# A change to a kernel

A Trainium2 kernel in raw Bass. Each change is traced through the code before it is run; then its result is given, and at the end why.

## The inputs

From the reference program:

~~~python
kernel_name = 'mk_seq_preln_d1_jaxref_r8_cdaf72'
_drawn_inputs = setup_inputs
def setup_inputs(seed: int=0):
    np.random.seed(seed)
    _w = jnp.asarray
    def _L0_attn_setup():
        import jax, jax.numpy as jnp
        import numpy as np
        E = 128
        H = 16
        HD = E // H
        MAX_REL = 20
        key = jax.random.key(seed)
        ks = jax.random.split(key, 12)
        B, S = (4, 128)
        def lin_w(k):
            return jax.random.normal(k, (E, E), dtype=jnp.float32) * (1.0 / np.sqrt(E))
        return {'hidden_states': jax.random.normal(ks[0], (B, S, E), dtype=jnp.float32), 'Wq': lin_w(ks[1]), 'bq': jnp.zeros((E,), jnp.float32), 'Wk': lin_w(ks[2]), 'bk': jnp.zeros((E,), jnp.float32), 'Wv': lin_w(ks[3]), 'bv': jnp.zeros((E,), jnp.float32), 'Wo': lin_w(ks[4]), 'bo': jnp.zeros((E,), jnp.float32), 'rel_k': jax.random.uniform(ks[5], (2 * MAX_REL + 1, HD), jnp.float32, -0.24, 0.24), 'rel_v': jax.random.uniform(ks[6], (2 * MAX_REL + 1, HD), jnp.float32, -0.24, 0.24)}
    _L0_attn_in = _L0_attn_setup()
    def _L0_ffn_setup():
        import jax, jax.numpy as jnp
        import numpy as np
        DIM = 128
        HIDDEN = 384
        SCALE = 1.0 / 127.0
        def _dequant(w_int, dtype):
            return w_int.astype(dtype) * jnp.asarray(SCALE, dtype)
        key = jax.random.key(seed)
        k_x, k_g, k_u, k_d = jax.random.split(key, 4)
        x = jax.random.normal(k_x, (4, 256, DIM), dtype=jnp.float32)
        w_gate = jax.random.randint(k_g, (HIDDEN, DIM), -127, 128, dtype=jnp.int32)
        w_up = jax.random.randint(k_u, (HIDDEN, DIM), -127, 128, dtype=jnp.int32)
        w_down = jax.random.randint(k_d, (DIM, HIDDEN), -127, 128, dtype=jnp.int32)
        return {'x': x, 'w_gate': w_gate, 'w_up': w_up, 'w_down': w_down}
    _L0_ffn_in = _L0_ffn_setup()
    _d = {'L0_attn_hidden_states': _L0_attn_in['hidden_states'], 'L0_attn_Wq': _L0_attn_in['Wq'], 'L0_attn_bq': _L0_attn_in['bq'], 'L0_attn_Wk': _L0_attn_in['Wk'], 'L0_attn_bk': _L0_attn_in['bk'], 'L0_attn_Wv': _L0_attn_in['Wv'], 'L0_attn_bv': _L0_attn_in['bv'], 'L0_attn_Wo': _L0_attn_in['Wo'], 'L0_attn_bo': _L0_attn_in['bo'], 'L0_attn_rel_k': _L0_attn_in['rel_k'], 'L0_attn_rel_v': _L0_attn_in['rel_v'], 'L0_ffn_w_gate': _L0_ffn_in['w_gate'], 'L0_ffn_w_up': _L0_ffn_in['w_up'], 'L0_ffn_w_down': _L0_ffn_in['w_down']}
    _x0 = _d['L0_attn_hidden_states']
    _d['L0_attn_hidden_states'] = jax.random.normal(jax.random.fold_in(jax.random.key(seed), 1), (16, 512, 128), dtype=_x0.dtype)
    del _x0
    return _d
def setup_inputs(seed=0):
    import zlib
    import numpy as np
    out = dict(_drawn_inputs(seed))
    spreads = {'L0_attn_bq': (0.0, 0.53),
     'L0_attn_bk': (0.0, 0.8),
     'L0_attn_bv': (0.0, 0.1),
     'L0_attn_bo': (0.0, 0.1)}
    factors = {'L0_attn_rel_k': 2.784}
    for name, (base, spread) in spreads.items():
        noise = np.random.default_rng([zlib.crc32(name.encode()), seed]).standard_normal(out[name].shape)
        drawn = base * np.exp(spread * noise) if base else spread * noise
        out[name] = jnp.asarray(drawn.astype(out[name].dtype))
    for name, factor in factors.items():
        out[name] = (out[name] * factor).astype(out[name].dtype)
    return out
~~~

## The kernel

This version passes the check below. Parts that the changes do not touch are left out, as marked.

~~~python
from contextlib import ExitStack
import numpy as np
import concourse.bass as bass
from concourse import mybir
F32 = mybir.dt.float32
BF16 = mybir.dt.bfloat16
I32 = mybir.dt.int32
ALU = mybir.AluOpType
ACT = mybir.ActivationFunctionType
AX_X = mybir.AxisListType.X
P = 128
B, S, E = 16, 512, 128
H, HD = 16, 8
REL = 20
NREL = 2 * REL + 1
T = S // P
U = B * T
F = 384
FC = F // P
# ... lines 20 to 24 left out
GROW = 96
DROW = GROW + 3
ROWS = DROW + 3
HG = 8
NG = H // HG
SUB = T * NG
QB = 16
# ... lines 32 to 34 left out
V16 = 16
# ... lines 36 to 38 left out
EXT_0 = 176
EXT = 2 * EXT_0 + 1
VW = 2 * T * H * V16
VGW = VW + 4 * T * H
def bc(ap, axis, n):
    ap = ap.unsqueeze(axis)
    shape = list(ap.shape)
    shape[axis] = n
    return ap.to_broadcast(shape)
class At:
# ... lines 49 to 51 left out
    def plus(self, n):
        return At(self.it, self.c + n, self.per, self.total)
    def count(self, each=1, extra=0):
        return self.it * (self.per * each) + (self.c * each + extra)
    def even(self, n):
        return self.it * (self.per // (2 * n)) + self.c // (2 * n)
    def exists(self):
        return not self.fixed or 0 <= self.it * self.per + self.c < self.total
    def since(self, n):
        return not self.fixed or self.it * self.per + self.c >= n
# ... lines 62 to 69 left out
class Memory:
    def __init__(self, nc, ctx):
        self.nc, self.ctx = nc, ctx
    def sb(self, name, shape, dt=F32):
        return self.ctx.enter_context(self.nc.sbuf_tensor(name, shape, dt))
    def ps(self, name, shape, dt=F32):
        return self.ctx.enter_context(self.nc.psum_tensor(name, shape, dt))
    def sem(self, name):
        return self.ctx.enter_context(self.nc.semaphore(name))
def setup_constants(nc, m, k, d):
# ... lines 80 to 86 left out
    bvb, rvb = m.sb("su_bvb", [P, P]), m.sb("su_rvb", [P, 2, HD])
    rkd = m.sb("su_rkd", [P, NREL])
# ... lines 89 to 97 stand in the diff
    toeplitz_k(k["zlo"][:, :], ZLO_W, 1 - QB - ZLO_0)
    toeplitz_k(k["zhi"][:, :], ZHI_W, 1 - QB - ZHI_0)
# ... lines 100 to 109 left out
    with nc.Block() as block:
# ... lines 111 to 115 left out
        def _(pool):
            n = 0
            def link(ins):
                nonlocal n
                n += 1
                ins.then_inc(s_id, 1)
                pool.wait_ge(s_id, n)
# ... lines 123 to 130 left out
            for b in range(WR):
                w = k["wmask"][b * WB * HD:(b + 1) * WB * HD, :]
                link(nc.gpsimd.affine_select(out=w, in_=ones[b * WB * HD:(b + 1) * WB * HD, 0:WB], compare_op=ALU.is_ge, fill=0.0,
                                             base=-HD * (WB - 1), pattern=[[HD, WB]], channel_multiplier=1))
# ... lines 135 to 140 stand in the diff
            def link(ins):
                nonlocal n
# ... lines 143 to 148 stand in the diff
            link(nc.vector.tensor_scalar(k["zhi"][:, :], k["zhi"][:, :], rkj[:, 1:2], None, ALU.subtract))
            for name, nq, side in (("tvd", P, 0), ("tvm", CW, 0), ("tvp", CW, 1)):
# ... lines 151 to 157 left out
            link(nc.vector.tensor_reduce(hm[:, :], k["ident"][:, :].rearrange("p (d h) -> p h d", h=H), AX_X, ALU.add))
            link(nc.vector.tensor_scalar(rkd[:, :], rkc[:, :], rkc[:, 0:1], None, ALU.subtract))
            link(nc.vector.tensor_scalar(k["relend"][:, :], hm[:, :], rkd[:, NREL - 1:NREL], None, ALU.mult))
            for i in range(2):
                link(nc.vector.tensor_tensor(k["relbd"][:, i, :].rearrange("p (h r) -> p h r", h=H),
                                             bc(rkd[:, 1 + REL * i:1 + REL * (i + 1)], 1, H),
                                             bc(hm[:, :], 2, REL), ALU.mult))
            link(nc.vector.tensor_reduce(k["red"][:, :, 0:HD],
                                         k["ident"][:, :].rearrange("p (b j d) -> p b d j", b=WR, d=HD), AX_X, ALU.add))
            for dst, src in ((k["wg"][:, :], wgi[:, :]), (k["wu"][:, :], wui[:, :]), (k["wd"][:, :, :], wdi[:, :, :])):
# ... lines 168 to 173 stand in the diff
    link(ins)
    nc.vector.memset(tmp["gap"][:, :], 0.0)
# ... lines 176 to 183 stand in the diff
    return ins
def stage_project(nc, m, k, d):
    X = [m.sb(f"a_x{p}", [P, T, E]) for p in range(2)]
    xn = m.sb("a_xn", [P, T, E])
# ... lines 188 to 194 stand in the diff
    tmp = {"st": m.sb("a_st", [P, T, 6]), "mv": m.sb("a_mv", [P, T, 2]), "std": m.sb("a_std", [P, T]),
           "rstd": m.sb("a_rstd", [P, T]), "gap": m.sb("a_gap", [P, 1])}
# ... lines 197 to 207 stand in the diff
    with nc.Block() as block:
        @block.sync
        def _(sp):
            def load_x(at):
                sp.dma_start(X[at.c % 2][:, :, :],
                             d["x"][bass.ds(at.count(), 1)].rearrange("o (t p) e -> p (o t) e", p=P)).then_inc(x_in[at.c % 2], 16)
            load_x(at0(0))
# ... lines 215 to 222 stand in the diff
                for part, slots in Q_SLOT.items():
                    sp.dma_start(dsts[0][:, slots[0]:slots[-1] + 1, :],
                                 bc(PARTS[p][:, 0, part, :], 1, len(slots))).then_inc(out[p], 16)
                sp.dma_start(d["qf"][bass.ds(at.count(), 1)].rearrange("o p t -> p (o t)"), QF[p][:, 0, :]).then_inc(out[p], 16)
                sp.wait_ge(s["ksplit"], at.count(1, 1))
# ... lines 228 to 233 left out
            for p in range(2):
                sp.wait_ge(out[p], 16 * NOUT * B // 2)
        @block.tensor
        def _(pe):
            def transposes(at):
                pe.wait_ge(s["xn"], at.count(1, 1))
                if at.since(1):
                    pe.wait_ge(s["xTs"], at.count())
# ... lines 242 to 297 stand in the diff
            def step(at):
                if at.plus(1).exists():
                    rows(at.plus(1))
# ... lines 301 to 306 stand in the diff
                if at.since(1):
                    pool.wait_ge(s["ksplit"], at.count())
                nc.gpsimd.tensor_tensor(kr[:, :], QF[p][:, 1, :], PARTS[p][:, 1, 0, :], ALU.subtract)
# ... lines 310 to 324 stand in the diff
                    done += 1
# ... lines 326 to 377 stand in the diff
    XT = m.sb("b_xt", [P, NQ4 * P])
    XN = [m.sb(f"b_xn{p}", [P, E]) for p in range(2)]
# ... lines 380 to 385 left out
    SC = [m.ps(f"b_s{p}", [P, 2, S]) for p in range(2)]
# ... lines 387 to 389 left out
    names = ("init", "a_ready", "a_used", "s_ready", "p_ready", "w_ready", "w_masked", "pv_ready", "xt_ready", "rd",
             "mp_ready", "mt_ready", "mt_copied", "xtt_ready", "norm", "m_out", "m_in", "xo_out0", "xo_out1",
# ... lines 392 to 398 stand in the diff
    def at0(c):
# ... lines 400 to 405 stand in the diff
            def load_kq(at):
                p = (at.c // T) % 2
# ... lines 408 to 411 left out
            def load_v(at):
                p = (at.c // T) % 2
                sp.dma_start(VG[p][:, :], d["vg"][bass.ds(at.it * 2 + at.c // T, 1)].rearrange("o p c -> (o p) c")).then_inc(v_in[p], 16)
            def load_qd(at):
# ... lines 416 to 423 stand in the diff
                sp.wait_ge(s["m_out"], at.count(16, 16))
# ... lines 425 to 431 stand in the diff
            load_kq(at0(T))
            load_v(at0(T))
            guard_rows(at0(0))
            def unit(at):
                if at.since(1):
                    sp.wait_ge(s["s_ready"], at.count(SUB))
# ... lines 438 to 450 left out
            for u in (U - 2, U - 1):
                sp.wait_ge(s["norm"], u + 1)
                sp.dma_start(d["xo"][u], XN[u % 2][:, :]).then_inc(xo_out[u % 2], 16)
            for p in range(2):
# ... lines 455 to 463 stand in the diff
                v = QD[p][:, :, :].rearrange("p h (b j) -> p (h b) j", j=QB)
                nc.gpsimd.tensor_tensor(v, v, bc(k["qmask"][:, :], 1, H * P // QB), ALU.mult).then_inc(s["qd_masked"], 1)
            run(pool, unit, PER, U)
        @block.tensor
        def _(pe):
            def row_scores(at, heads):
                p, i = (at.c // T) % 2, at.c % T
                if at.c % T == 0 and heads[0] == 0:
                    pe.wait_ge(kq_in[p], (at.even(T) + 1) * (16 * NKQ))
                for h in heads:
                    if at.since(1) or h >= 2:
                        pe.wait_ge(s["a_used"], at.count(H, h - 1))
                    nc.tensor.matmul(PA[h % 2][:, :], Q[p][0:GROW, h, i * P:(i + 1) * P], K[p][0:GROW, h, :],
                                     start=True, stop=True).then_inc(s["a_ready"], 1)
            def scores(at, c):
# ... lines 479 to 485 left out
                for hh in range(HG):
# ... lines 487 to 493 left out
                    else:
                        ins = nc.tensor.matmul(out[:, hh // 4, (hh % 4) * P:(hh % 4 + 1) * P], lhs,
                                               Q[p][0:rows, h, i * P:(i + 1) * P],
                                               start=hh % 4 == 0, stop=True, skip_group_check=True)
# ... lines 498 to 505 stand in the diff
                        ins = nc.tensor.matmul(o, z[:, x0:x0 + P], QD[at.c % 2][:, HG * g:HG * g + HG, b * QB:(b + 1) * QB],
                                               start=False, stop=True, skip_group_check=True)
                ins.then_inc(s["s_ready"], 1)
            def value_products(at, t):
# ... lines 510 to 516 left out
                for g in range(H // NQ4):
                    for a in range(NQ4):
                        h = NQ4 * a + g
                        nc.tensor.matmul(PV[32 * a:32 * a + V16, g * P:(g + 1) * P], v[:, 0 if t <= i else 1, t, h, :],
                                         PR[at.c % 2][:, t, h, :], start=(t == 0 and g == 0), stop=True,
                                         skip_group_check=True)
# ... lines 523 to 548 left out
            def output_transposes(at):
                pe.wait_ge(s["xt_ready"], at.count(1, 1))
                for g in range(NQ4):
# ... lines 552 to 567 stand in the diff
                        if c == 1:
# ... lines 569 to 588 left out
                    if c == 5:
# ... lines 590 to 595 stand in the diff
            pe.wait_ge(s["norm"], U - 1)
# ... lines 597 to 602 left out
        def _(act):
            def exponentials(at, c):
# ... lines 605 to 609 left out
                if window(t, i):
                    src = SC[c % 2][:, :, :].rearrange("p c (h q) -> p c h q", h=HG)
                    out = out.rearrange("p h (c q) -> p c h q", c=2)
                else:
                    src = SC[c % 2][:, :, :].rearrange("p c (h q) -> p (c h) q", q=P)
# ... lines 615 to 633 left out
            run(act, unit, PER, U)
# ... lines 635 to 644 stand in the diff
                for h in heads:
                    dve.wait_ge(s["a_ready"], at.count(H, h + 1))
                    nc.vector.reduce_max(MX[at.c % 2][:, h:h + 1], PA[h % 2][:, :], AX_X).then_inc(s["a_used"], 1)
            def link(at, n, ins):
                ins.then_inc(s["dv"], 1)
                dve.wait_ge(s["dv"], at.count(MCH - 1, n))
# ... lines 651 to 673 left out
            def normalise(at):
                dve.wait_ge(s["xtt_ready"], at.count(1, 1))
                v = MI[:, :].rearrange("p (n c) -> p n c", c=32)
                nc.vector.reciprocal(RD[:, :], v[:, :, HD]).then_inc(s["rd"], 1)
                dve.wait_ge(s["rd"], at.count(1, 1))
                if at.since(2):
                    dve.wait_ge(xo_out[at.c % 2], at.even(1) * 16)
                xn = XN[at.c % 2][:, :].rearrange("p (a g d) -> p g a d", a=NQ4, d=HD)
                nc.vector.tensor_tensor(xn, MI[:, :].rearrange("p (g a c) -> p g a c", g=NQ4, a=NQ4)[:, :, :, 0:HD],
                                        bc(RD[:, :].rearrange("p (g a) -> p g a", g=NQ4), 3, HD), ALU.mult).then_inc(s["norm"], 1)
# ... lines 684 to 686 left out
            def unit(at):
                before = at.plus(-1)
# ... lines 689 to 701 stand in the diff
            keep_values(end, 1)
            normalise(end)
def stage_output(nc, m, k, d):
    XA, X, X1 = ([m.sb(f"c_{n}{p}", [P, T, E]) for p in range(2)] for n in ("xa", "x", "x1"))
    XNT = [m.sb(f"c_xnT{p}", [P, S]) for p in range(2)]
    xn, fin, aT = m.sb("c_xn", [P, T, E]), m.sb("c_fin", [P, T, E]), m.sb("c_aT", [P, S])
# ... lines 708 to 720 stand in the diff
        @block.sync
        def _(sp):
            def load(at):
                p = at.c % 2
                sp.dma_start(XA[p][:, :, :], d["xo"][bass.ds(at.count(T), T)].rearrange("t p e -> p t e")).then_inc(x_in[p], 16)
                sp.dma_start(X[p][:, :, :], d["x"][bass.ds(at.count(), 1)].rearrange("o (t p) e -> p (o t) e", p=P)).then_inc(x_in[p], 16)
            load(at0(0))
            load(at0(1))
            def step(at):
                if at.plus(2).exists():
                    sp.wait_ge(s["x1"], at.count(1, 1))
                    load(at.plus(2))
                sp.wait_ge(s["fin"], at.count(1, 1))
                sp.dma_start(d["out"][bass.ds(at.count(), 1)].rearrange("o (t p) e -> p (o t) e", p=P), fin[:, :, :]).then_inc(s["out"], 16)
            run(sp, step, 2, B)
# ... lines 736 to 755 stand in the diff
                for t in range(T):
                    ins = nc.tensor.matmul(py[:, t * P:(t + 1) * P], aT[:, t * P:(t + 1) * P], k["wo"][:, :], start=True, stop=True)
# ... lines 758 to 830 stand in the diff
                    dve.wait_ge(s["fin"], at.count(1, -1))
                dve.wait_ge(s["y"], at.count(1, 1))
# ... lines 833 to 844 stand in the diff
                if at.since(1):
                    dve.wait_ge(s["down"], at.count())
                nc.vector.tensor_tensor(hh[:, c, :], sg[:, c, :], PU[(at.c * FC + c) % 2][:, :], ALU.mult).then_inc(s["hid"], 1)
            residual(at0(0))
# ... lines 849 to 859 stand in the diff
                nc.vector.tensor_tensor(fin[:, :, :], po[:, :].rearrange("p (t e) -> p t e", t=T), X1[at.c % 2][:, :, :], ALU.add).then_inc(s["fin"], 1)
            run(dve, step, 2, B)
def program(nc, d):
# ... lines 863 to 866 left out
    with ExitStack() as keep:
        m = Memory(nc, keep)
        k = {"ident": m.sb("ident", [P, P]), "qmask": m.sb("qmask", [P, QB]), "wmask": m.sb("wmask", [P, WB]),
             "red": m.sb("red", [P, WR, V16]), "zlo": m.sb("zlo", [P, ZLO_W]), "zhi": m.sb("zhi", [P, ZHI_W]),
             "tvd": m.sb("tvd", [P, P * HD]), "tvm": m.sb("tvm", [P, CW * HD]), "tvp": m.sb("tvp", [P, CW * HD]),
# ... lines 872 to 878 stand in the diff
def kernel(**inputs):
# ... lines 880 to 886 left out
    arrays = {
# ... lines 888 to 892 left out
        "rkj": np.tile(rel_k[[0, NREL - 1]].T, (QB, 1)),
# ... lines 894 to 903 left out
~~~

## The check

Each version is built for the chip and then run in the instruction-level simulator with its race detector on. The run must end, and the outputs must be finite and agree with the reference within bounds. A version can fail by a data race, a semaphore race, a deadlock, NaN or inf, wrong values, a read of memory that it has not written, or a refusal by the build. The simulator fills memory that was never written with NaN and refuses most reads of bytes that still belong to an earlier tile.

## Change 1, to the kernel above

~~~diff
--- before.py
+++ after.py
@@ -89,9 +89,8 @@
     hm = m.sb("su_hm", [P, H])
     loads = []
     def toeplitz_k(dst, width, first):
-        for jr in range(QB):
-            src = d["rkx"][:, EXT_0 + first + jr:EXT_0 + first + jr + width]
-            loads.append((dst[jr * HD:(jr + 1) * HD, :], src))
+        src = bass.AP(d["rkx"].tensor, EXT_0 + first, [[1, QB], [EXT, HD], [1, width]])
+        loads.append((dst, src))
     def toeplitz_v(dst, nq, first):
         src = bass.AP(d["rvx"].tensor, (EXT_0 + first) * HD, [[HD, P], [1, nq * HD]])
         loads.append((dst, src))
@@ -135,6 +134,8 @@
                 link(nc.gpsimd.affine_select(out=w, in_=w, compare_op=ALU.is_ge, fill=0.0,
                                              base=HD * WB - 1, pattern=[[-HD, WB]], channel_multiplier=-1))
             link(nc.gpsimd.memset(k["red"][:, :, :], 0.0))
+            for p in range(2):
+                nc.gpsimd.memset(k["q"][p][:, :, :], 0.0)
         @block.vector
         def _(dve):
             n = 0
@@ -143,6 +144,11 @@
                 n += 1
                 ins.then_inc(s_v, 1)
                 dve.wait_ge(s_v, n)
+            for p in range(2):
+                nc.vector.memset(k["k"][p][0:GROW, :, :], 0.0)
+                nc.vector.memset(k["k"][p][GROW:P, :, :], 1.0)
+                link(nc.vector.memset(k["vg"][p][:, 0:VW], 0.0))
+                nc.vector.memset(k["vg"][p][:, 0:VW].rearrange("p (n c) -> p n c", c=V16)[:, :, HD:HD + 1], 1.0)
             dve.wait_ge(s_ld, 16 * len(loads))
             dve.wait_ge(s_id, 5 + 2 * WR + 1)
             link(nc.vector.tensor_scalar(k["zlo"][:, :], k["zlo"][:, :], rkj[:, 0:1], None, ALU.subtract))
@@ -168,6 +174,7 @@
                 link(nc.vector.tensor_copy(dst, src))
                 link(nc.vector.tensor_scalar(dst, dst, float(np.float32(1.0 / 127.0)), None, ALU.mult))
             link(nc.vector.memset(k["eps"][:, :], EPS))
+            link(nc.vector.memset(k["root"][:, :], -0.5))
 def layernorm_statistics(nc, x, tmp, link, s_var):
     for t in range(T):
         ins = nc.vector.bn_stats(tmp["st"][:, t, :], x[:, t, :])
@@ -176,8 +183,12 @@
     for t in range(T):
         ins = nc.vector.bn_aggr(tmp["mv"][:, t, :], tmp["st"][:, t, :])
     ins.then_inc(s_var, 1)
-def layernorm_rows(nc, x, xn, tmp, link):
-    link(nc.vector.reciprocal(tmp["rstd"][:, :], tmp["std"][:, :]))
+def inverse_deviation(nc, pool, k, tmp, at, s_var, s_eps, s_rstd):
+    pool.wait_ge(s_var, at.count(1, 1))
+    nc.gpsimd.tensor_tensor(tmp["std"][:, :], tmp["mv"][:, :, 1], k["eps"][:, 0:1].to_broadcast([P, T]), ALU.add).then_inc(s_eps, 1)
+    pool.wait_ge(s_eps, at.count(1, 1))
+    nc.gpsimd.tensor_tensor(tmp["rstd"][:, :], tmp["std"][:, :], k["root"][:, 0:1].to_broadcast([P, T]), ALU.pow).then_inc(s_rstd, 1)
+def layernorm_rows(nc, x, xn, tmp):
     for t in range(T):
         ins = nc.vector.tensor_scalar(xn[:, t, :], x[:, t, :], tmp["mv"][:, t, 0:1], tmp["rstd"][:, t:t + 1],
                                       ALU.subtract, ALU.mult)
@@ -188,7 +199,7 @@
     xnT = m.sb("a_xnT", [P, S])
     QF = [m.sb(f"a_qf{p}", [P, 2, S]) for p in range(2)]
     PARTS = [m.sb(f"a_parts{p}", [P, 2, 3, S], BF16) for p in range(2)]
-    VT = [m.sb(f"a_vt{p}", [P, VGW]) for p in range(2)]
+    VT = k["vg"]
     qr, kr = m.sb("a_qr", [P, S]), m.sb("a_kr", [P, S])
     db, dr = m.sb("a_db", [P, 3, T * H], BF16), m.sb("a_dr", [P, T * H])
     gr = m.sb("a_gr", [P, 2, T, H])
@@ -197,11 +208,11 @@
     pT, pq, pk, pv = (m.ps(f"a_p{n}", [P, S]) for n in "tqkv")
     pd = m.ps("a_pd", [P, T * H])
     pr = [m.ps(f"a_pr{n}", [P, S]) for n in range(2)]
-    names = ("x_in0", "x_in1", "var", "std", "xn", "xT", "xTs", "proj", "fevac", "qsplit", "ksplit", "vevac", "ends",
-             "dsplit", "rel", "relmax", "vdone", "out0", "out1", "dv", "pl", "vinit")
+    names = ("x_in0", "x_in1", "var", "eps", "rstd", "xn", "xT", "xTs", "proj", "fevac", "qsplit", "ksplit", "vevac",
+             "ends", "dsplit", "rel", "relmax", "vdone", "out0", "out1", "dv", "stats", "pl")
     s = {n: m.sem("a_s_" + n) for n in names}
     x_in, out = ([s[f"{n}{p}"] for p in range(2)] for n in ("x_in", "out"))
-    NLINK = 1 + 1 + 2 + 3 + 1
+    NLINK = 2 + 3 + 1
     NOUT = 3 + 4 + 1 + 1
     def at0(c):
         return At(0, c, 2, B)
@@ -215,8 +226,8 @@
             load_x(at0(1))
             def step(at):
                 p = at.c % 2
-                sp.wait_ge(s["xn"], at.count(1, 1))
                 if at.plus(2).exists():
+                    sp.wait_ge(s["xn"], at.count(1, 1))
                     load_x(at.plus(2))
                 dsts = [d[n][bass.ds(at.count(), 1)].rearrange("o s p t -> p (o s) t") for n in ("qop", "kop")]
                 sp.wait_ge(s["qsplit"], at.count(1, 1))
@@ -242,56 +253,63 @@
                 for t in range(T):
                     ins = nc.tensor.transpose(pT[:, t * P:(t + 1) * P], xn[:, t, :], k["ident"][:, :])
                 ins.then_inc(s["xT"], 1)
-            def projections(at):
-                pe.wait_ge(s["xTs"], at.count(1, 1))
-                if at.since(1):
-                    pe.wait_ge(s["fevac"], at.count())
+            def project(at, n):
+                if n == 0:
+                    pe.wait_ge(s["xTs"], at.count(1, 1))
+                    if at.since(1):
+                        pe.wait_ge(s["fevac"], at.count())
+                if n < 2:
+                    nc.tensor.matmul((pq, pk)[n][:, :], k[("wq", "wk")[n]][:, :], xnT[:, :],
+                                     start=True, stop=True).then_inc(s["proj"], 1)
+                    return
+                if at.since(1):
                     pe.wait_ge(s["vevac"], at.count())
-                nc.tensor.matmul(pq[:, :], k["wq"][:, :], xnT[:, :], start=True, stop=True)
-                nc.tensor.matmul(pk[:, :], k["wk"][:, :], xnT[:, :], start=True, stop=True)
                 for t in range(T):
                     ins = nc.tensor.matmul(pv[:, t * P:(t + 1) * P], xnT[:, t * P:(t + 1) * P], k["wv"][:, :],
                                            start=True, stop=True)
                 ins.then_inc(s["proj"], 1)
-            def relative_terms(at):
-                p = at.c % 2
+            def ends(at):
                 pe.wait_ge(s["fevac"], at.count(1, 1))
                 if at.since(1):
                     pe.wait_ge(s["dsplit"], at.count())
                 for t in range(T):
-                    ins = nc.tensor.matmul(pd[:, t * H:(t + 1) * H], QF[p][:, 0, t * P:(t + 1) * P], k["relend"][:, :],
-                                           start=True, stop=True)
+                    ins = nc.tensor.matmul(pd[:, t * H:(t + 1) * H], QF[at.c % 2][:, 0, t * P:(t + 1) * P],
+                                           k["relend"][:, :], start=True, stop=True)
                 ins.then_inc(s["ends"], 1)
-                for t in range(T):
+            def relative_terms(at, t):
+                for i in range(2):
                     if t or at.since(1):
-                        pe.wait_ge(s["relmax"], at.count(T, t))
-                    for i in range(2):
-                        ins = nc.tensor.matmul(pr[i][:, 0:H * REL], PARTS[p][:, 0, 0, t * P:(t + 1) * P],
-                                               k["relbd"][:, i, :], start=True, stop=True)
-                    ins.then_inc(s["rel"], 1)
+                        pe.wait_ge(s["relmax"], at.count(2 * T, 2 * t + i - 1))
+                    nc.tensor.matmul(pr[i][:, 0:H * REL], PARTS[at.c % 2][:, 0, 0, t * P:(t + 1) * P],
+                                     k["relbd"][:, i, :], start=True, stop=True).then_inc(s["rel"], 1)
             transposes(at0(0))
-            projections(at0(0))
+            for n in range(3):
+                project(at0(0), n)
             def step(at):
-                if at.plus(1).exists():
-                    transposes(at.plus(1))
-                    projections(at.plus(1))
-                relative_terms(at)
+                after = at.plus(1)
+                ends(at)
+                relative_terms(at, 0)
+                if after.exists():
+                    transposes(after)
+                for t in range(1, T):
+                    relative_terms(at, t)
+                    if after.exists():
+                        project(after, t - 1)
             run(pe, step, 2, B)
         @block.scalar
         def _(act):
             def rows(at):
                 p = at.c % 2
-                act.wait_ge(s["var"], at.count(1, 1))
-                nc.scalar.activation(tmp["std"][:, :], tmp["mv"][:, :, 1], ACT.Sqrt, bias=k["eps"][:, 0:1]).then_inc(s["std"], 1)
                 act.wait_ge(s["xT"], at.count(1, 1))
                 if at.since(1):
-                    act.wait_ge(s["proj"], at.count())
+                    act.wait_ge(s["proj"], at.count(3))
                 nc.scalar.copy(xnT[:, :], pT[:, :]).then_inc(s["xTs"], 1)
-                act.wait_ge(s["proj"], at.count(1, 1))
+                act.wait_ge(s["proj"], at.count(3, 1))
                 if at.since(2):
                     act.wait_ge(out[p], at.even(1) * (16 * NOUT))
                 nc.scalar.activation(PARTS[p][:, 0, 0, :], pq[:, :], ACT.Identity, bias=k["bq"][:, 0:1])
                 nc.scalar.activation(QF[p][:, 0, :], pq[:, :], ACT.Identity, bias=k["bq"][:, 0:1])
+                act.wait_ge(s["proj"], at.count(3, 2))
                 nc.scalar.activation(PARTS[p][:, 1, 0, :], pk[:, :], ACT.Identity, bias=k["bk0"][:, 0:1])
                 nc.scalar.activation(QF[p][:, 1, :], pk[:, :], ACT.Identity, bias=k["bk0"][:, 0:1]).then_inc(s["fevac"], 1)
             rows(at0(0))
@@ -301,6 +319,10 @@
             run(act, step, 2, B)
         @block.gpsimd
         def _(pool):
+            def deviation(at):
+                inverse_deviation(nc, pool, k, tmp, at, s["var"], s["eps"], s["rstd"])
+            deviation(at0(0))
+            deviation(at0(1))
             def step(at):
                 p = at.c % 2
                 pool.wait_ge(s["fevac"], at.count(1, 1))
@@ -310,15 +332,11 @@
                 nc.gpsimd.tensor_tensor(PARTS[p][:, 1, 1, :], QF[p][:, 1, :], PARTS[p][:, 1, 0, :], ALU.subtract).then_inc(s["pl"], 1)
                 pool.wait_ge(s["pl"], at.count(1, 1))
                 nc.gpsimd.tensor_tensor(PARTS[p][:, 1, 2, :], kr[:, :], PARTS[p][:, 1, 1, :], ALU.subtract).then_inc(s["ksplit"], 1)
+                if at.plus(2).exists():
+                    deviation(at.plus(2))
             run(pool, step, 2, B)
         @block.vector
         def _(dve):
-            for p in range(2):
-                nc.vector.memset(VT[p][:, 0:VW], 0.0).then_inc(s["vinit"], 1)
-            dve.wait_ge(s["vinit"], 2)
-            for p in range(2):
-                nc.vector.memset(VT[p][:, 0:VW].rearrange("p (n c) -> p n c", c=V16)[:, :, HD:HD + 1], 1.0).then_inc(s["vinit"], 1)
-            dve.wait_ge(s["vinit"], 4)
             def linker(at, done):
                 def link(ins):
                     nonlocal done
@@ -326,52 +344,57 @@
                     ins.then_inc(s["dv"], 1)
                     dve.wait_ge(s["dv"], at.count(NLINK, done))
                 return link
-            def normalise(at, link):
+            def statistics(at):
                 p = at.c % 2
+                def link(ins):
+                    ins.then_inc(s["stats"], 1)
+                    dve.wait_ge(s["stats"], at.count(1, 1))
                 dve.wait_ge(x_in[p], at.even(1) * 16 + 16)
                 layernorm_statistics(nc, X[p], tmp, link, s["var"])
-                dve.wait_ge(s["std"], at.count(1, 1))
+            def normalise(at):
+                dve.wait_ge(s["rstd"], at.count(1, 1))
                 if at.since(1):
                     dve.wait_ge(s["xT"], at.count())
-                layernorm_rows(nc, X[p], xn, tmp, link).then_inc(s["xn"], 1)
-            normalise(at0(0), linker(at0(0), 0))
+                layernorm_rows(nc, X[at.c % 2], xn, tmp).then_inc(s["xn"], 1)
+            for b in range(2):
+                statistics(at0(b))
+                normalise(at0(b))
             def step(at):
                 p = at.c % 2
-                if at.plus(1).exists():
-                    normalise(at.plus(1), linker(at, 2))
-                    link = linker(at, 2 + 2)
-                else:
-                    link = linker(at, 2)
+                link = linker(at, 0)
                 dve.wait_ge(s["fevac"], at.count(1, 1))
                 link(nc.vector.tensor_tensor(qr[:, :], QF[p][:, 0, :], PARTS[p][:, 0, 0, :], ALU.subtract))
                 link(nc.vector.tensor_copy(PARTS[p][:, 0, 1, :], qr[:, :]))
                 nc.vector.tensor_tensor(PARTS[p][:, 0, 2, :], qr[:, :], PARTS[p][:, 0, 1, :], ALU.subtract).then_inc(s["qsplit"], 1)
+                dve.wait_ge(s["ends"], at.count(1, 1))
+                link(nc.vector.tensor_copy(db[:, 0, :], pd[:, :]))
+                nc.vector.tensor_tensor(dr[:, :], pd[:, :], db[:, 0, :], ALU.subtract).then_inc(s["dsplit"], 1)
+                dve.wait_ge(s["proj"], at.count(3, 3))
                 for side in range(2):
                     o = VT[p][:, side * VW // 2:(side + 1) * VW // 2].rearrange("p (t h c) -> p t h c", t=T, h=H)
                     ins = nc.vector.tensor_tensor(o[:, :, :, 0:HD], pv[:, :].rearrange("p (t h d) -> p t h d", t=T, h=H),
                                                   bc(k["bv2"][:, side, :].rearrange("p (h d) -> p h d", h=H), 1, T), ALU.add)
                 ins.then_inc(s["vevac"], 1)
-                dve.wait_ge(s["ends"], at.count(1, 1))
-                link(nc.vector.tensor_copy(db[:, 0, :], pd[:, :]))
-                nc.vector.tensor_tensor(dr[:, :], pd[:, :], db[:, 0, :], ALU.subtract).then_inc(s["dsplit"], 1)
                 dve.wait_ge(s["dsplit"], at.count(1, 1))
                 link(nc.vector.tensor_copy(db[:, 1, :], dr[:, :]))
                 link(nc.vector.tensor_tensor(db[:, 2, :], dr[:, :], db[:, 1, :], ALU.subtract))
                 nc.vector.tensor_copy(VT[p][:, VW + T * H:VGW], db[:, :, :].rearrange("p c n -> p (c n)"))
                 for t in range(T):
-                    dve.wait_ge(s["rel"], at.count(T, t + 1))
                     for i in range(2):
-                        ins = nc.vector.reduce_max(gr[:, i, t, :], pr[i][:, 0:H * REL].rearrange("p (h r) -> p h r", h=H), AX_X)
-                    ins.then_inc(s["relmax"], 1)
-                dve.wait_ge(s["relmax"], at.count(T, T))
+                        dve.wait_ge(s["rel"], at.count(2 * T, 2 * t + i + 1))
+                        nc.vector.reduce_max(gr[:, i, t, :], pr[i][:, 0:H * REL].rearrange("p (h r) -> p h r", h=H),
+                                             AX_X).then_inc(s["relmax"], 1)
+                if at.plus(2).exists():
+                    statistics(at.plus(2))
+                dve.wait_ge(s["relmax"], at.count(2 * T, 2 * T))
                 link(nc.vector.tensor_tensor(gr[:, 0, :, :], gr[:, 0, :, :], gr[:, 1, :, :], ALU.max))
                 nc.vector.tensor_scalar(VT[p][:, VW:VW + T * H].rearrange("p (t h) -> p t h", t=T), gr[:, 0, :, :], 0.0, None,
                                         ALU.max).then_inc(s["vdone"], 1)
+                if at.plus(2).exists():
+                    normalise(at.plus(2))
             run(dve, step, 2, B)
 def stage_attend(nc, m, k, d):
-    K = [m.sb(f"b_k{p}", [P, H, S], BF16) for p in range(2)]
-    Q = [m.sb(f"b_q{p}", [P, H, S], BF16) for p in range(2)]
-    VG = [m.sb(f"b_v{p}", [P, VGW]) for p in range(2)]
+    K, Q, VG = k["k"], k["q"], k["vg"]
     QD = [m.sb(f"b_qd{p}", [P, H, P]) for p in range(2)]
     PR = [m.sb(f"b_p{p}", [P, T, H, P]) for p in range(2)]
     WM = m.sb("b_wm", [P, 2, P // (2 * WR * WB), H, WB])
@@ -392,7 +415,7 @@
              "qd_masked", "dv", "kq_in0", "kq_in1", "v_in0", "v_in1", "qd_in0", "qd_in1")
     s = {n: m.sem("b_s_" + n) for n in names}
     kq_in, v_in, qd_in, xo_out = ([s[f"{n}{p}"] for p in range(2)] for n in ("kq_in", "v_in", "qd_in", "xo_out"))
-    NKQ, NQD = 2, QB
+    NKQ, NQD = 2, 1
     MCH = 6
     SCALE = float(1.0 / np.sqrt(np.float32(HD)))
     PER = 2 * T
@@ -400,6 +423,13 @@
         return At(0, c, PER, U)
     def window(t, i):
         return abs(t - i) <= 1
+    def blocks(t, i):
+        return {0: range(P // QB), -1: range(2), 1: range(P // QB - 2, P // QB)}.get(t - i, range(0))
+    def row_heads(i, c):
+        other = (5, 6, 6, 5, 7, 3, 3, 5)
+        work = np.cumsum([0] + [2 + len(blocks(n // NG, i)) + other[n] for n in range(SUB)])
+        first, last = (int(round(H * w / work[-1])) for w in work[c:c + 2])
+        return range(first, last)
     with nc.Block() as block:
         @block.sync
         def _(sp):
@@ -416,8 +446,7 @@
                 p = at.c % 2
                 i = at.c % T
                 src = d["qf"][bass.ds(at.it * 2 + at.c // T, 1), :, i * P:(i + 1) * P].rearrange("o (d h) t -> (o d) h t", h=H)
-                for jr in range(QB):
-                    sp.dma_start(QD[p][jr * HD:(jr + 1) * HD, :, :], src).then_inc(qd_in[p], 16)
+                sp.dma_start(QD[p][:, :, :], bc(src, 0, QB)).then_inc(qd_in[p], 16)
             def guard_rows(at):
                 sp.wait_ge(s["mt_copied"], at.count(1, 1))
                 sp.dma_start(d["gt"][at.c % 2], MT[:, :]).then_inc(s["m_out"], 16)
@@ -425,7 +454,6 @@
                 p, i = (at.c // T) % 2, at.c % T
                 sp.dma_start(Q[p][GROW:ROWS, :, i * P:(i + 1) * P], d["gt"][at.c % 2].rearrange("(c h) q -> c h q", h=H))\
                     .then_inc(s["m_in"], 16)
-            sp.wait_ge(s["init"], 4)
             load_kq(at0(0))
             load_v(at0(0))
             load_qd(at0(0))
@@ -455,9 +483,6 @@
                 sp.wait_ge(xo_out[p], 16 * U // 2)
         @block.gpsimd
         def _(pool):
-            for p in range(2):
-                ins = nc.gpsimd.memset(Q[p][:, :, :], 0.0)
-            ins.then_inc(s["init"], 1)
             def unit(at):
                 p = at.c % 2
                 pool.wait_ge(qd_in[p], at.even(1) * (16 * NQD) + 16 * NQD)
@@ -498,8 +523,7 @@
                 if window(t, i):
                     if c == NG * max(i - 1, 0):
                         pe.wait_ge(s["qd_masked"], at.count(1, 1))
-                    blocks = {0: range(P // QB), -1: range(2), 1: range(P // QB - 2, P // QB)}[t - i]
-                    for b in blocks:
+                    for b in blocks(t, i):
                         z, z0 = (k["zlo"], ZLO_0) if t <= i else (k["zhi"], ZHI_0)
                         x0 = z0 + (t - i) * P - QB * b
                         o = out[:, b // 4, :].rearrange("p (h q) -> p h q", h=HG)[:, :, (b % 4) * QB:(b % 4 + 1) * QB]
@@ -552,16 +576,19 @@
                     ins = nc.tensor.transpose(MI[:, g * P:(g + 1) * P], XT[:, g * P:(g + 1) * P], k["ident"][:, :])
                 ins.then_inc(s["xtt_ready"], 1)
             MIB = MI[0:6 * H, 0:P // 2].bitcast(BF16)
-            pe.wait_ge(s["init"], 4)
+            pe.wait_ge(s["init"], 1)
             row_scores(at0(0), range(H))
             guard_transpose(at0(0))
             row_scores(at0(1), range(H))
             def unit(at):
                 before = at.plus(-1)
                 for c in range(SUB):
-                    if at.plus(2).exists():
-                        row_scores(at.plus(2), range(2 * c, 2 * c + 2))
+                    heads = row_heads(at.c % T, c) if at.plus(2).exists() else ()
+                    if heads:
+                        row_scores(at.plus(2), heads[:1])
                     scores(at, c)
+                    if heads[1:]:
+                        row_scores(at.plus(2), heads[1:2])
                     if before.exists():
                         if c == 0:
                             value_products(before, T - 1)
@@ -590,6 +617,8 @@
                         value_products(at, 1)
                     if c == 7:
                         value_products(at, 2)
+                    if heads[2:]:
+                        row_scores(at.plus(2), heads[2:])
             run(pe, unit, PER, U)
             end = at0(U - 1)
             value_products(end, T - 1)
@@ -635,10 +664,6 @@
             output_copy(at0(U - 1))
         @block.vector
         def _(dve):
-            for p in range(2):
-                nc.vector.memset(K[p][0:GROW, :, :], 0.0)
-            for p in range(2):
-                nc.vector.memset(K[p][GROW:P, :, :], 1.0).then_inc(s["init"], 1)
             nc.vector.memset(PV[:, :], 0.0)
             nc.vector.tensor_copy(idb[:, :], k["ident"][:, :]).then_inc(s["init"], 1)
             def row_max(at, heads):
@@ -689,13 +714,14 @@
                 if at.plus(1).exists():
                     guard_parts(at.plus(1))
                 for c in range(SUB):
-                    if at.plus(2).exists():
-                        row_max(at.plus(2), range(2 * c, 2 * c + 2))
-                    if at.plus(-1).exists():
+                    heads = row_heads(at.c % T, c) if at.plus(2).exists() else ()
+                    row_max(at.plus(2), heads[:2])
+                    if before.exists():
                         if c in (1, 2):
                             keep_values(before, c - 1)
                         if c == 4:
                             normalise(before)
+                    row_max(at.plus(2), heads[2:])
             run(dve, unit, PER, U)
             end = at0(U - 1)
             keep_values(end, 0)
@@ -708,13 +734,12 @@
     sg, hh = m.sb("c_sg", [P, FC, S]), m.sb("c_hh", [P, FC, S])
     tmp = {"st": m.sb("c_st", [P, T, 6]), "mv": m.sb("c_mv", [P, T, 2]), "std": m.sb("c_std", [P, T]),
            "rstd": m.sb("c_rstd", [P, T]), "gap": m.sb("c_gap", [P, 1])}
-    pT, py, po = m.ps("c_pt", [P, S]), m.ps("c_py", [P, S]), m.ps("c_po", [P, S])
+    pA, pT, py, po = (m.ps(f"c_p{n}", [P, S]) for n in ("a", "t", "y", "o"))
     PG, PU = ([m.ps(f"c_p{n}{p}", [P, S]) for p in range(2)] for n in "gu")
-    names = ("in0", "in1", "xb", "aT", "aTs", "y", "x1", "var", "std", "xn", "xT", "xTs", "gate", "up", "silu", "hid",
+    names = ("in0", "in1", "xb", "aT", "aTs", "y", "x1", "var", "eps", "rstd", "xn", "xT", "xTs", "gate", "up", "silu", "hid",
              "down", "fin", "out", "dv")
     s = {n: m.sem("c_s_" + n) for n in names}
     x_in = [s[f"in{p}"] for p in range(2)]
-    NLINK = 2
     def at0(c):
         return At(0, c, 2, B)
     with nc.Block() as block:
@@ -736,20 +761,31 @@
             sp.wait_ge(s["out"], 16 * B)
         @block.gpsimd
         def _(pool):
-            def step(at):
+            def biased(at):
                 x = X[at.c % 2]
                 pool.wait_ge(x_in[at.c % 2], at.even(1) * 32 + 32)
                 nc.gpsimd.tensor_tensor(x[:, :, :], x[:, :, :], bc(k["bo"][:, :], 1, T), ALU.add).then_inc(s["xb"], 1)
+            def deviation(at):
+                inverse_deviation(nc, pool, k, tmp, at, s["var"], s["eps"], s["rstd"])
+            biased(at0(0))
+            deviation(at0(0))
+            biased(at0(1))
+            def step(at):
+                if at.plus(1).exists():
+                    deviation(at.plus(1))
+                if at.plus(2).exists():
+                    biased(at.plus(2))
             run(pool, step, 2, B)
         @block.tensor
         def _(pe):
+            def attention_transposes(at):
+                pe.wait_ge(x_in[at.c % 2], at.even(1) * 32 + 32)
+                if at.since(1):
+                    pe.wait_ge(s["aTs"], at.count())
+                for t in range(T):
+                    ins = nc.tensor.transpose(pA[:, t * P:(t + 1) * P], XA[at.c % 2][:, t, :], k["ident"][:, :])
+                ins.then_inc(s["aT"], 1)
             def output_projection(at):
-                pe.wait_ge(x_in[at.c % 2], at.even(1) * 32 + 32)
-                if at.since(1):
-                    pe.wait_ge(s["xTs"], at.count())
-                for t in range(T):
-                    ins = nc.tensor.transpose(pT[:, t * P:(t + 1) * P], XA[at.c % 2][:, t, :], k["ident"][:, :])
-                ins.then_inc(s["aT"], 1)
                 pe.wait_ge(s["aTs"], at.count(1, 1))
                 if at.since(1):
                     pe.wait_ge(s["x1"], at.count())
@@ -758,73 +794,72 @@
                 ins.then_inc(s["y"], 1)
             def row_transposes(at):
                 pe.wait_ge(s["xn"], at.count(1, 1))
+                if at.since(1):
+                    pe.wait_ge(s["xTs"], at.count())
                 for t in range(T):
                     ins = nc.tensor.transpose(pT[:, t * P:(t + 1) * P], xn[:, t, :], k["ident"][:, :])
                 ins.then_inc(s["xT"], 1)
-            def gate_and_up(at):
-                pe.wait_ge(s["xTs"], at.count(1, 1))
-                for c in range(FC):
-                    n = (at.c * FC + c) % 2
-                    if c >= 2 or at.since(1):
-                        pe.wait_ge(s["hid"], at.count(FC, c - 1))
-                    nc.tensor.matmul(PG[n][:, :], k["wg"][:, c * P:(c + 1) * P], XNT[at.c % 2][:, :], start=True, stop=True).then_inc(s["gate"], 1)
-                    nc.tensor.matmul(PU[n][:, :], k["wu"][:, c * P:(c + 1) * P], XNT[at.c % 2][:, :], start=True, stop=True).then_inc(s["up"], 1)
-            def down(at):
-                pe.wait_ge(s["hid"], at.count(FC, FC))
-                if at.since(1):
+            def gate_and_up(at, c):
+                n = (at.c * FC + c) % 2
+                if c == 0:
+                    pe.wait_ge(s["xTs"], at.count(1, 1))
+                if c >= 2 or at.since(1):
+                    pe.wait_ge(s["hid"], at.count(FC, c - 1))
+                nc.tensor.matmul(PG[n][:, :], k["wg"][:, c * P:(c + 1) * P], XNT[at.c % 2][:, :], start=True, stop=True).then_inc(s["gate"], 1)
+                nc.tensor.matmul(PU[n][:, :], k["wu"][:, c * P:(c + 1) * P], XNT[at.c % 2][:, :], start=True, stop=True).then_inc(s["up"], 1)
+            def down(at, c):
+                pe.wait_ge(s["hid"], at.count(FC, c + 1))
+                if c == 0 and at.since(1):
                     pe.wait_ge(s["fin"], at.count())
                 for t in range(T):
-                    for c in range(FC):
-                        ins = nc.tensor.matmul(po[:, t * P:(t + 1) * P], hh[:, c, t * P:(t + 1) * P], k["wd"][:, c, :],
-                                               start=c == 0, stop=c == FC - 1)
-                ins.then_inc(s["down"], 1)
+                    ins = nc.tensor.matmul(po[:, t * P:(t + 1) * P], hh[:, c, t * P:(t + 1) * P], k["wd"][:, c, :],
+                                           start=c == 0 and t == 0, stop=c == FC - 1, skip_group_check=True)
+                if c == FC - 1:
+                    ins.then_inc(s["down"], 1)
+            attention_transposes(at0(0))
             output_projection(at0(0))
+            attention_transposes(at0(1))
             row_transposes(at0(0))
             def step(at):
                 after = at.plus(1)
+                gate_and_up(at, 0)
                 if after.exists():
                     output_projection(after)
-                gate_and_up(at)
+                for c in range(1, FC):
+                    gate_and_up(at, c)
+                for c in range(FC):
+                    down(at, c)
                 if after.exists():
                     row_transposes(after)
-                down(at)
+                if at.plus(2).exists():
+                    attention_transposes(at.plus(2))
             run(pe, step, 2, B)
         @block.scalar
         def _(act):
             def transposed_attention(at):
                 act.wait_ge(s["aT"], at.count(1, 1))
-                nc.scalar.copy(aT[:, :], pT[:, :]).then_inc(s["aTs"], 1)
-            def root(at):
-                act.wait_ge(s["var"], at.count(1, 1))
-                nc.scalar.activation(tmp["std"][:, :], tmp["mv"][:, :, 1], ACT.Sqrt, bias=k["eps"][:, 0:1]).then_inc(s["std"], 1)
+                if at.since(1):
+                    act.wait_ge(s["y"], at.count())
+                nc.scalar.copy(aT[:, :], pA[:, :]).then_inc(s["aTs"], 1)
             def transposed_rows(at):
                 act.wait_ge(s["xT"], at.count(1, 1))
                 nc.scalar.copy(XNT[at.c % 2][:, :], pT[:, :]).then_inc(s["xTs"], 1)
             transposed_attention(at0(0))
-            root(at0(0))
+            transposed_attention(at0(1))
             transposed_rows(at0(0))
             def step(at):
-                after = at.plus(1)
-                if after.exists():
-                    transposed_attention(after)
-                    root(after)
                 for c in range(FC):
                     act.wait_ge(s["gate"], at.count(FC, c + 1))
                     if at.since(1):
                         act.wait_ge(s["hid"], at.count(FC, c - FC + 1))
                     nc.scalar.activation(sg[:, c, :], PG[(at.c * FC + c) % 2][:, :], ACT.Silu).then_inc(s["silu"], 1)
-                if after.exists():
-                    transposed_rows(after)
+                if at.plus(1).exists():
+                    transposed_rows(at.plus(1))
+                if at.plus(2).exists():
+                    transposed_attention(at.plus(2))
             run(act, step, 2, B)
         @block.vector
         def _(dve):
-            def linker(at, done):
-                def link(ins):
-                    nonlocal done
-                    done += 1
-                    ins.then_inc(s["dv"], 1)
-                    dve.wait_ge(s["dv"], at.count(NLINK, done))
-                return link
             def residual(at):
                 p = at.c % 2
                 if at.since(2):
@@ -833,12 +868,15 @@
                 dve.wait_ge(s["xb"], at.count(1, 1))
                 nc.vector.tensor_tensor(X1[p][:, :, :], py[:, :].rearrange("p (t e) -> p t e", t=T), X[p][:, :, :], ALU.add).then_inc(s["x1"], 1)
                 dve.wait_ge(s["x1"], at.count(1, 1))
-                layernorm_statistics(nc, X1[p], tmp, linker(at, 0), s["var"])
+                def link(ins):
+                    ins.then_inc(s["dv"], 1)
+                    dve.wait_ge(s["dv"], at.count(1, 1))
+                layernorm_statistics(nc, X1[p], tmp, link, s["var"])
             def normalise(at):
-                dve.wait_ge(s["std"], at.count(1, 1))
+                dve.wait_ge(s["rstd"], at.count(1, 1))
                 if at.since(1):
                     dve.wait_ge(s["xT"], at.count())
-                layernorm_rows(nc, X1[at.c % 2], xn, tmp, linker(at, 1)).then_inc(s["xn"], 1)
+                layernorm_rows(nc, X1[at.c % 2], xn, tmp).then_inc(s["xn"], 1)
             def hidden(at, c):
                 dve.wait_ge(s["silu"], at.count(FC, c + 1))
                 dve.wait_ge(s["up"], at.count(FC, c + 1))
@@ -849,11 +887,13 @@
             normalise(at0(0))
             def step(at):
                 after = at.plus(1)
+                hidden(at, 0)
                 if after.exists():
                     residual(after)
+                hidden(at, 1)
+                if after.exists():
                     normalise(after)
-                for c in range(FC):
-                    hidden(at, c)
+                hidden(at, 2)
                 dve.wait_ge(s["down"], at.count(1, 1))
                 if at.since(1):
                     dve.wait_ge(s["out"], at.count(16))
@@ -872,7 +912,10 @@
              "wq": m.sb("wq", [P, P]), "wk": m.sb("wk", [P, P]), "wv": m.sb("wv", [P, P]), "wo": m.sb("wo", [P, P]),
              "bq": m.sb("bq", [P, 1]), "bk0": m.sb("bk0", [P, 1]), "relend": m.sb("relend", [P, H]),
              "bv2": m.sb("bv2", [P, 2, P]), "bo": m.sb("bo", [P, P]), "relbd": m.sb("relbd", [P, 2, H * REL], BF16),
-             "wg": m.sb("wg", [P, F]), "wu": m.sb("wu", [P, F]), "wd": m.sb("wd", [P, FC, P]), "eps": m.sb("eps", [P, 1])}
+             "wg": m.sb("wg", [P, F]), "wu": m.sb("wu", [P, F]), "wd": m.sb("wd", [P, FC, P]), "eps": m.sb("eps", [P, 1]), "root": m.sb("root", [P, 1]),
+             "k": [m.sb(f"k{p}", [P, H, S], BF16) for p in range(2)],
+             "q": [m.sb(f"q{p}", [P, H, S], BF16) for p in range(2)],
+             "vg": [m.sb(f"vg{p}", [P, VGW]) for p in range(2)]}
         for stage in (setup_constants, stage_project, stage_attend, stage_output):
             with ExitStack() as ctx:
                 stage(nc, Memory(nc, ctx), k, d)
~~~

### Trace

1. Hunks in diff order.
- Setup: `toeplitz_k` becomes one DMA per table. Pool zeroes `k["q"]`; DVE fills `k["k"]`, `k["vg"]` and `k["root"]`.
- Layernorm: the root moves from ACT to Pool (`eps`, `rstd` semaphores, `ALU.pow`).
- Project: `VT = k["vg"]`; `proj` counts 3 per item, `rel`/`relmax` 8; statistics and normalise run two items ahead; `NLINK` = 6.
- Attend: K, Q and VG come from `k`; `NQD` = 1; `init` drops to 1; `row_heads` distributes the row scores.
- Output: new bank `pA`; `down` is split by c; the transposes and bias add run ahead.
- Program: `k`, `q`, `vg` and `root` become persistent.

2. Table load. Old row jr*HD+d held `rkx[d, EXT_0+first+jr+w]`. The new pattern `[[1, QB], [EXT, HD], [1, width]]` gives jr + d*EXT + w from the same origin, in the same order over 128 rows. The wait is `16 * len(loads)`, so it follows the list. The source has three dims against a two-dim destination, with equal element counts; the lines issuing it are left out.

3. Who fills the persistent buffers? `vg` columns 0:VW are zeroed under `link`, then column HD gets 1.0. Later linked DVE work follows in the same queue. Columns VW:VGW are written by project before `vdone`. The Pool memsets of `q` carry no increment; could the first `load_kq` overtake them? Pool later raises `ksplit`, SP waits on it in project, and the Trainium skill (GPSIMD) says an instruction completes only when all eight cores have. Each core takes instructions in order, so a `ksplit` implies the memsets are done. K's memsets precede linked DVE work. SP drains `out[p]` before project ends, so `load_v` cannot overwrite `vg` under a store.

4. `init`. The old four were Pool 1, K memsets 2, idb 1. Only the idb copy remains, and PE waits `init` 1. SP's wait of 4 is gone along with the memsets it guarded. This closes on `pe.wait_ge(s["init"], 1)`.

5. Space. Persistent K, Q and VG are 32 + 32 + 18 KiB, moved rather than added in attend; project loses its own 18 KiB `VT`. `root` is a few bytes. Output's PSUM is pA, pT, py, po, two PG and two PU: eight 2 KiB banks, exactly full.

6. Pool layernorm. `std` = var + eps, wait `s_eps`, then pow with `root` = -0.5, then `rstd`. All operands are SBUF. DVE's `normalise(at)` waits `rstd` before `layernorm_rows`, so `mv` is not rewritten while Pool reads it: the next statistics follow in DVE order. Pool rewrites `rstd` only after the next `var`, which follows the DVE rows that read it.

7. Project start. DVE: statistics(0) raises var 1; Pool raises rstd 1; normalise(0) raises xn 1. normalise(1) needs xT 1 from `transposes(at0(0))`, which needs only xn 1. Pool's deviation(1) gets var 2. Step(0): PE ends waits fevac 1, from ACT after proj 1 and 2. `transposes(1)` needs xn 2 and xTs 1. normalise(2) needs xT 2 and rstd 3; Pool gives that after ksplit 1 and var 3, and statistics(2) precedes the wait. No cycle. load_x(2) waits xn 1, which protects X[0].

8. Counts. `rel`: t=0, i=0 and i=1 raise 1 and 2 without waiting. t=1, i=0 waits relmax 1, the previous reader of pr[0]. Item 1, t=0 waits 7 then 8, again the last readers of pr[0] and pr[1]. proj for item 1 is 4, 5, 6: ACT waits 3 before rewriting xnT, then 4 and 5; DVE waits 6 before pv. Links are two in the q split, three in d, one for gr: six, equal to `NLINK`. Item 15 skips the lookahead on every engine.

9. PARTS reuse: rows(at+2) waits project(at+2, 0), which PE issues in step(at+1) after all relative_terms(at); `out[p]` covers the stores. Closed.

10. `row_heads`. For i=0 work is 15, 16, 10, 9, 9, 5, 5, 7, boundaries 0, 3, 7, 9, 11, 12, 13, 15, 16. For i=1: 2, 4, 7, 10, 12, 14, 15, 16. For i=2: 1, 3, 5, 7, 10, 13, 14, 16. For i=3: 1, 3, 5, 6, 9, 10, 13, 16. Each covers 16 heads, and c=0 always starts at head 0, so the `kq_in` wait survives.

11. Can the PA pair deadlock? Head h waits for head h-2's reduction. Worst is i=0, c=1: heads 3, 4, 5, 6. DVE reduces 3 and 4 before `keep_values`, so 5 and 6 can issue; then head 7 at c=2 needs 5, behind `keep_values(before, 0)`. Its `w_ready` comes from `relative_values(before, 0)`, which PE issues at c=1, ahead of heads 5 and 6. At c=4 there are at most three heads, and the third waits only for the first, reduced before `normalise(before)`. For i=2, c=5, head 11 needs head 9, behind that normalise, so `output_transposes` must be issued by c=4. Its call sits among left-out lines before the `if c == 5` branch, so its slot is not printed; no printed line contradicts it. `row_max` with an empty tuple does nothing.

12. QD load. The source broadcast over jr gives rows (jr, d), as before; one DMA adds 16, and the Pool wait uses `NQD` = 1. The d and h strides are regular. The source is four-dim against a three-dim destination with equal counts; the Trainium skill does not say whether these shapes are refused.

13. Output, `down`. Start is true only at c=0, t=0. The Trainium skill (PSUM) says that clears the bank's bits, so t=1..3 at c=0 overwrite and c=1, 2 add. No later start clears the partial sums. po's reuse waits `fin`, and each c waits `hid` c+1.

14. Output ordering. attention_transposes(1) waits aTs 1; ACT's copy(1) waits y 1 before rewriting aT. In step(0), output_projection(1) needs aTs 2 and x1 1. DVE does hidden 0, residual(1) on y 2 and xb 2, hidden 1, normalise(1) on rstd 2, hidden 2. Pool's deviation(1) precedes biased(2), so waiting for load(2) cannot withhold rstd. gate_and_up(1, 0) uses bank 1 and waits hid 2, its last reader; gate_and_up(1, 1) waits 3. row_transposes(1) waits xn 2 and xTs 1. XA's refill waits x1, beyond its reader. In the last item all lookaheads are skipped. No cycle.

15. Weighing. No ordering or count fault follows from the printed lines. Residual risks are the two DMA shapes, Pool's pow, and the unseen transpose slot. The riskiest new access is the shared `vg`, closed by SP's final `out[p]` waits; the new accumulation order is closed by `start=c == 0 and t == 0`. The forecast is a pass.

Verdict before the run: it passes the check (chance of passing: 77 in 100).

### Result

The version passed the check.

## Why change 1 passed

A near version deadlocked:

~~~text
DeadlockException: Deadlock detected!
simulate(): machine quiescent with 29 timeline(s) still parked — deadlock:
  core 0 I-1165: parked on SemWait { wait: SyncWait { sync_type: semaphore, id: 124, ant_name: Some("a_s_dv"), wait_mode: sem_ge_imm, wait_value: Some(108), wait_reg: None }, receive_overhead_ns: 7 }
  core 0 I-1207: parked on SemWait { wait: SyncWait { sync_type: semaphore, id: 97, ant_name: Some("barrier_Pool_Activation_PE_DVE_SP_release"), wait_mode: sem_ge_imm, wait_value: Some(1), wait_reg: None }, receive_overhead_ns: 4 }
[cut]
~~~

From that version to this one (the hunks that bear on the fault; 3 others are left out):

~~~diff
--- before.py
+++ after.py
@@ -210,8 +210,8 @@
     pr = [m.ps(f"a_pr{n}", [P, S]) for n in range(2)]
     names = ("x_in0", "x_in1", "var", "eps", "rstd", "xn", "xT", "xTs", "proj", "fevac", "qsplit", "ksplit", "vevac",
-             "ends", "dsplit", "rel", "relmax", "vdone", "out0", "out1", "dv", "pl")
+             "ends", "dsplit", "rel", "relmax", "vdone", "out0", "out1", "dv", "stats", "pl")
     s = {n: m.sem("a_s_" + n) for n in names}
     x_in, out = ([s[f"{n}{p}"] for p in range(2)] for n in ("x_in", "out"))
-    NLINK = 2 + 3 + 1 + 1
+    NLINK = 2 + 3 + 1
     NOUT = 3 + 4 + 1 + 1
     def at0(c):
@@ -345,6 +345,9 @@
                     dve.wait_ge(s["dv"], at.count(NLINK, done))
                 return link
-            def statistics(at, link):
+            def statistics(at):
                 p = at.c % 2
+                def link(ins):
+                    ins.then_inc(s["stats"], 1)
+                    dve.wait_ge(s["stats"], at.count(1, 1))
                 dve.wait_ge(x_in[p], at.even(1) * 16 + 16)
                 layernorm_statistics(nc, X[p], tmp, link, s["var"])
@@ -355,9 +358,9 @@
                 layernorm_rows(nc, X[at.c % 2], xn, tmp).then_inc(s["xn"], 1)
             for b in range(2):
-                statistics(at0(b), linker(at0(0), b))
+                statistics(at0(b))
                 normalise(at0(b))
             def step(at):
                 p = at.c % 2
-                link = linker(at, 2)
+                link = linker(at, 0)
                 dve.wait_ge(s["fevac"], at.count(1, 1))
                 link(nc.vector.tensor_tensor(qr[:, :], QF[p][:, 0, :], PARTS[p][:, 0, 0, :], ALU.subtract))
@@ -383,5 +386,5 @@
                                              AX_X).then_inc(s["relmax"], 1)
                 if at.plus(2).exists():
-                    statistics(at.plus(2), link)
+                    statistics(at.plus(2))
                 dve.wait_ge(s["relmax"], at.count(2 * T, 2 * T))
                 link(nc.vector.tensor_tensor(gr[:, 0, :, :], gr[:, 0, :, :], gr[:, 1, :, :], ALU.max))
~~~

The place most easily broken is the DVE link counter, because `statistics` runs only `if at.plus(2).exists()` while every target multiplies the item number by one constant. The printed code decides it: a cumulative wait needs each earlier item to have made exactly that many increments.

This version gives statistics its own semaphore, `stats`. It rises once per item, with target `at.count(1, 1)`. What stays on `dv` is unconditional: two links in the q split, three for d and one for `gr`, so `NLINK = 2 + 3 + 1` holds for all 16 items. The last item's first target is 6*15+1 = 91, after 90 earlier increments.

The near version passed `link` to `statistics(at.plus(2), link)`, with `NLINK = 2 + 3 + 1 + 1` and `linker(at, 2)`. The prologue gives 2 and items 0 to 13 give 7 each, making 100. Item 14 has no item 16 to serve, gives 6, and leaves 106. Item 15's first link raises 107 and waits for 7*15+3 = 108. The message shows that value parked on `a_s_dv`; the current count of 107 is computed, not printed. The other parked timelines likely follow from this one.

The trace in hindsight. The forecast was right. Step 8 did most to decide it: it counted six `dv` links against `NLINK` and saw that item 15 skips the lookahead. It did not count `stats` or test its target `at.count(1, 1)`, though moving that increment off `dv` is what prevents the near version's deadlock. The pass settles, for the checker, the two DMA shapes left open in steps 2 and 12, Pool's pow, and the transpose slot in step 11, which rested on left-out lines. None of this was run on a chip.

To carry over. When a look-ahead call inside a step increments a semaphore whose target is items times a constant, count the increments of the last items, where the look-ahead is skipped. A separate counter per kind of work keeps each count constant per item.
